# A change to a kernel

A Trainium2 kernel in raw Bass. Each change is traced through the code before it is run; then its result is given, and at the end why.

## The inputs

From the reference program:

~~~python
kernel_name = 'mk_seq_postln_d2_jaxref_r8_29ec37'
~~~

The reference program's inputs, by name, type and shape:

~~~text
L0_attn_resid_pre: float32 [8, 256, 128]
L0_attn_W_Q: float32 [16, 128, 64]
L0_attn_b_Q: float32 [16, 64]
L0_attn_W_K: float32 [16, 128, 64]
L0_attn_b_K: float32 [16, 64]
L0_attn_W_V: float32 [16, 128, 64]
L0_attn_b_V: float32 [16, 64]
L0_attn_W_O: float32 [16, 64, 128]
L0_attn_b_O: float32 [128]
L0_attn_ln1_w: float32 [128]
L0_attn_ln1_b: float32 [128]
L0_attn_ln2_w: float32 [128]
L0_attn_ln2_b: float32 [128]
L0_ffn_Wr: float32 [128, 16]
L0_ffn_br: float32 [16]
L0_ffn_W1: float32 [16, 128, 256]
L0_ffn_b1: float32 [16, 256]
L0_ffn_W2: float32 [16, 256, 128]
L0_ffn_b2: float32 [16, 128]
L1_attn_W1: float32 [1, 128]
L1_attn_b1: float32 [128]
L1_attn_W2: float32 [256, 128]
L1_ffn_wqkv: float32 [2, 128, 1536]
L1_ffn_q_scale: float32 [2, 64]
L1_ffn_k_scale: float32 [2, 64]
L1_ffn_wo: float32 [2, 512, 128]
L1_ffn_ln_g: float32 [2, 128]
L1_ffn_ln_b: float32 [2, 128]
L1_ffn_w1: float32 [2, 128, 682]
L1_ffn_b1: float32 [2, 682]
L1_ffn_w2: float32 [2, 341, 128]
L1_ffn_b2: float32 [2, 128]
~~~

## The kernel

This version passes the check below. Parts that the changes do not touch are left out, as marked.

~~~python
import concourse.bass as bass
from concourse import mybir
from contextlib import ExitStack
F32 = mybir.dt.float32
BF16 = mybir.dt.bfloat16
I32 = mybir.dt.int32
ALU = mybir.AluOpType
ACT = mybir.ActivationFunctionType
AX = mybir.AxisListType
P = 128
D = 128
B, S = 8, 256
TB = S // P
NT = B * TB
CH = 4
NC = NT // CH
EPS = 1e-5
H0, DH = 16, 64
PAIRS0 = H0 // 2
SLOTS = B * PAIRS0
WCOLS = 3 * P + 2
NE, HE = 16, 256
KE = HE // P
LAYERS, H1, WIN = 2, 8, 64
INNER = H1 * DH
PAIRS1 = H1 // 2
HID = 341
FCH = [(0, 128), (128, 128), (256, HID - 256)]
SCRATCH = 11264
NEG = -1e30
R_BQ, R_BK, R_BV, R_BO, R_LN1W, R_LN1B, R_CB1 = 0, 8, 16, 24, 25, 26, 27
R_B1, R_LV = 28, 60
LV = 8
FREE = 1
def build_program(nc, A, out):
    with ExitStack() as ctx:
        def sb(name, shape, dt=F32):
            return ctx.enter_context(nc.sbuf_tensor(name, shape, dt))
        def sem(name):
            return ctx.enter_context(nc.semaphore(name))
        psum = ctx.enter_context(nc.psum_tensor("psum", [P, 8, 512], F32))
        def bank(k):
            return psum[:, k, :]
        ident = sb("ident", [P, P])
        identb = sb("identb", [P, P], BF16)
        causal = sb("causal", [P, P])
# ... lines 47 to 53 left out
        vrows = [sb(f"vrows{i}", [P, P]) for i in range(2)]
        vec = sb("vec", [P, P])
        bo_all = sb("bo_all", [P, D])
        w_qkv0 = sb("w_qkv0", [P, PAIRS0, WCOLS])
        w_o0 = sb("w_o0", [P, PAIRS0, D])
        ln2w = sb("ln2w", [P, D])
        ln2b = sb("ln2b", [P, D])
        w_r = sb("w_r", [P, NE])
        br = sb("br", [P, NE])
        b2e = sb("b2e", [NE, D])
        w1c = sb("w1c", [P, D])
        w2c = sb("w2c", [P, 2, D])
# ... lines 66 to 71 left out
        tab = sb("tab", [P, 4, TB, DH])
        qks = sb("qks", [P, 2, LAYERS, DH])
        rot = sb("rot", [P, LAYERS, 4, TB, DH])
        stream = sb("stream", [P, 3 * NT, D])
        x3 = stream[:, 0:NT, :]
        acc = stream[:, NT:2 * NT, :]
        x0 = stream[:, 2 * NT:3 * NT, :]
        x5 = x0
        big = sb("big", [P, SLOTS * S])
        zT = big[:, :].rearrange("p (g n) -> p g n", n=S)
# ... lines 82 to 88 left out
        def carve(which, dims, dt=F32):
# ... lines 90 to 94 left out
            assert at[which] <= (SLOTS * S, SCRATCH)[which], (which, at)
# ... lines 96 to 98 left out
        def from_scratch(*dims):
            return carve(1, dims)
        xT = sb("xT", [P, NT * P])
        comb = sb("comb", [P, NT, NE])
# ... lines 103 to 106 left out
        x_in = sem("x_in")
        w_in = sem("w_in")
        rows_zero = sem("rows_zero")
        rows_in = [sem(f"rows_in{i}") for i in range(2)]
        qkv_in, wo_in, bias_in = sem("qkv_in"), sem("wo_in"), sem("bias_in")
        const_ready = sem("const_ready")
        vec_ps = sem("vec_ps")
        vec_ready = sem("vec_ready")
        bo_ps = sem("bo_ps")
        phase_done = sem("phase_done")
        def apart(eng):
            eng.wait_ge(const_ready, 1)
        def c_count(c, which):
            return min(2 * c + 3, 2 * NC) if which else max(2 * c, 1)
        def end_phase(eng, n):
            eng.drain().then_inc(phase_done, 1)
            eng.wait_ge(phase_done, 4 * n)
        a_var, a_rstd, a_xn, a_tr, a_xt = (sem(f"a_{n}") for n in ("var", "rstd", "xn", "tr", "xt"))
        xn = x3
        bv_wide = acc[:, 0:PAIRS0, :]
        bv_ready = sem("bv_ready")
        bo_ready = sem("bo_ready")
# ... lines 129 to 161 stand in the diff
        lg = from_scratch(NT, NE)
        ex = from_scratch(NT, NE)
        rmax = from_scratch(NT)
        rsum = from_scratch(NT)
        m8 = from_scratch(NT, 8)
        top2 = from_scratch(NT, 8)
        rest = from_scratch(NT, NE)
        combT = [from_scratch(CH * P)[0:NE] for i in range(2)]
        (c_x0, c_top, c_o, c_mid, c_u, c_var, c_rstd, c_x1, c_xtps, c_xt, c_lg, c_sub, c_exp, c_comb,
         c_two, c_ctps, c_ct, c_yb, c_acc) = (sem(f"c_{n}") for n in (
             "x0", "top", "o", "mid", "u", "var", "rstd", "x1", "xtps", "xt", "lg", "sub", "exp",
# ... lines 173 to 175 left out
        w2e = [sb(f"w2e{i}", [P, KE, D]) for i in range(2)]
        gE = [from_scratch(KE, CH * P) for i in range(2)]
        b1x = [from_scratch(KE) for i in range(2)]
        we_in = [sem(f"we_in{i}") for i in range(2)]
        u_ready, g_ready, y_ready, acc_done = (sem(n) for n in ("u_ready", "g_ready", "y_ready", "acc_done"))
# ... lines 181 to 183 left out
        x2 = [from_big(TB, D) for _ in range(4)]
        sqj = two(from_big, TB, D)
# ... lines 186 to 188 left out
        nrm = two(from_big, TB, D)
# ... lines 190 to 194 left out
        (e_var, e_rstd, e_x2, e_ssq, e_mq, e_rn, e_nrm, e_xnps, e_xn, e_sim, e_rel, e_ctr, e_zb, e_log, e_sp,
         e_o, e_y, e_yvar, e_yrstd, e_x3) = (sem(f"e_{n}") for n in (
             "var", "rstd", "x2", "ssq", "mq", "rn", "nrm", "xnps", "xn", "sim", "rel", "ctr", "zb", "log",
             "sp", "o", "y", "yvar", "yrstd", "x3"))
# ... lines 199 to 206 left out
        t1 = two(from_big, INNER)
        t2 = two(from_big, INNER)
        qk = [two(from_big, 2 * INNER) for _ in range(2)]
# ... lines 210 to 225 left out
        xm = two(from_scratch, TB, D)
        hn = from_scratch(TB, D)
# ... lines 228 to 230 left out
        UNITS = LAYERS * B
        (f_xc, f_xT, f_hT, f_qk, f_sq, f_rot, f_add, f_ss, f_rk, f_kn, f_rq, f_rq8, f_vps, f_v, f_tr, f_trs,
         f_s, f_nb, f_e, f_p, f_t, f_pt0, f_pt1, f_z, f_zsb, f_wo, f_xm, f_sh, f_var, f_rstd, f_hn,
         f_h2ps, f_h2, f_g, f_a, f_gl, f_hg, f_w2, f_x, f_zero, f_wqk, f_wv, f_wwo, f_wf1, f_wf2) = (
             sem(f"f_{n}") for n in (
                 "xc", "xT", "hT", "qk", "sq", "rot", "add", "ss", "rk", "kn", "rq", "rq8", "vps", "v", "tr",
                 "trs", "s", "nb", "e", "p", "t", "pt0", "pt1", "z", "zsb", "wo", "xm", "sh", "var", "rstd",
                 "hn", "h2ps", "h2", "g", "a", "gl", "hg", "w2", "x", "zero", "wqk", "wv", "wwo", "wf1", "wf2"))
        layer_in = sem("layer_in")
        h_var, h_rstd, h_out = sem("h_var"), sem("h_rstd"), sem("h_out")
        def live(m):
            return not isinstance(m, int) or 0 <= m < UNITS
        def hidden_bank(half_, c):
            return bank(7)[0:FCH[c][1], c * S:(c + 1) * S] if c < 2 else bank(6)[0:FCH[c][1], half_ * S:(half_ + 1) * S]
        def layer1_load(load, la, parts):
            if "qk" in parts:
                load(wqkv1[:, 0:2 * INNER], A["L1_ffn_wqkv"][la, :, 0:2 * INNER])
            if "v" in parts:
                load(wqkv1[:, 2 * INNER:], A["L1_ffn_wqkv"][la, :, 2 * INNER:])
            if "o" in parts:
                load(wo1[:], A["L1_ffn_wo"][la].rearrange("(a p) d -> p a d", p=P))
            if "f1" in parts:
                load(wf1[:], A["L1_ffn_w1"][la])
            if "f2" in parts:
# ... lines 255 to 263 stand in the diff
            full = (2, UNITS - 4)
            for n in range(-3, full[0]):
                step(n, n % 2)
            with eng.Fori(0, (full[1] - full[0]) // 2) as i:
                for s in range(2):
                    step(i * 2 + (full[0] + s), s)
            for n in range(full[1], UNITS + 2):
                step(n, n % 2)
                if after:
                    after(n - full[1])
# ... lines 274 to 276 left out
        out_sem = sem("out_sem")
# ... lines 278 to 280 left out
        def _(sp_):
            sp_.dma_start(x0[:], A["L0_attn_resid_pre"].rearrange("b (t p) d -> p (b t) d", p=P)).then_inc(x_in, 16)
            sp_.wait_ge(rows_zero, 1)
            for r, src_ in ((R_LN1W, one("L0_attn_ln1_w")), (R_LN1B, one("L0_attn_ln1_b")), (R_CB1, one("L1_attn_b1"))):
                sp_.dma_start(vrows[0][r:r + 1, :], src_).then_inc(rows_in[0], 16)
            for r, name in ((R_BQ, "Q"), (R_BK, "K"), (R_BV, "V")):
                sp_.dma_start(vrows[0][r:r + PAIRS0, :], A[f"L0_attn_b_{name}"].rearrange("(a two) k -> a (two k)", two=2)
                              ).then_inc(rows_in[0], 16)
            for j, name in enumerate("QKV"):
                for h in range(2):
                    o = j * P + h * DH
                    sp_.dma_start(w_qkv0[:, :, o:o + DH],
                                  A[f"L0_attn_W_{name}"].rearrange("(a two) d k -> two d a k", two=2)[h]).then_inc(qkv_in, 16)
            sp_.dma_start(w_o0[:], A["L0_attn_W_O"].rearrange("h k d -> (h k) d").rearrange("(a p) d -> p a d", p=P)
# ... lines 295 to 300 stand in the diff
                if later(g - 1):
                    sp_.wait_ge(b_v, g - 1)
                    sp_.wait_ge(b_qksb, g - 1)
                sp_.dma_start(wst[s][:], w_qkv0[:, a, :]).then_inc(staged[s], 16)
                sp_.dma_start(xst[s][:], xT[:, bass.ds(b * S, S)]).then_inc(staged[s], 16)
            for a in range(PAIRS0):
                stage(0, a, a, a % 2)
            with sp_.Fori(1, B) as b:
                with sp_.Fori(0, PAIRS0 // 2) as pp:
                    for s in range(2):
                        stage(b, pp * 2 + s, b * PAIRS0 + pp * 2 + s, s)
            for e in range(2):
                sp_.dma_start(w1e[e][:], A["L0_ffn_W1"][e]).then_inc(we_in[e], 16)
                sp_.dma_start(w2e[e][:], A["L0_ffn_W2"][e].rearrange("(k p) d -> p k d", p=P)).then_inc(we_in[e], 16)
            with sp_.Fori(1, NE // 2) as i:
                for e in range(2):
                    sp_.wait_ge(y_ready, i * (2 * NC) + ((e - 1) * NC + 2))
                    sp_.dma_start(w1e[e][:], A["L0_ffn_W1"][i * 2 + e]).then_inc(we_in[e], 16)
                    sp_.dma_start(w2e[e][:], A["L0_ffn_W2"][i * 2 + e].rearrange("(k p) d -> p k d", p=P)).then_inc(we_in[e], 16)
            sp_.wait_ge(phase_done, 16)
            sp_.dma_start(lv[:], vec[:, R_LV:R_LV + LV]).then_inc(layer_in, 16)
# ... lines 322 to 324 left out
            def second(dst, src_):
                sp_.dma_start(dst, src_).then_inc(layer_in, 16)
# ... lines 327 to 331 left out
            layer1_load(second, 1, ("qk",))
# ... lines 333 to 335 left out
            layer1_load(second, 1, ("v",))
# ... lines 337 to 348 left out
            layer1_load(second, 1, ("f2",))
# ... lines 350 to 357 left out
        def _(pool):
# ... lines 359 to 361 left out
            pool.memset(causal[:], 1.0)
# ... lines 363 to 369 left out
            pool.affine_select(out=causal[:], in_=causal[:], compare_op=ALU.is_ge, fill=0.0, base=0,
# ... lines 371 to 377 left out
            pool.affine_select(out=carry[:], in_=carry[:], compare_op=ALU.not_equal, fill=1.0,
                               base=-(P - 1), pattern=[[-1, P]], channel_multiplier=1)
            pool.drain()
            pool.affine_select(out=band0[:], in_=band0[:], compare_op=ALU.is_ge, fill=NEG, base=WIN,
                               pattern=[[0, 2], [1, P]], channel_multiplier=-1)
            pool.affine_select(out=band1[:], in_=band1[:], compare_op=ALU.is_ge, fill=NEG, base=0,
                               pattern=[[0, 2], [1, 192]], channel_multiplier=-1)
            pool.tensor_copy(identb[:], ident[:])
            pool.drain().then_inc(const_ready, 1)
            for c in range(NC):
# ... lines 388 to 426 stand in the diff
            def ln_rstd(c, which):
                k = 2 * (c % 2) + which
                pool.tensor_tensor(rstd[:, k, :], ve[:, k, :], mhalf[:, 0:CH], ALU.pow).then_inc(c_rstd, 1)
            for q in range(NC + 1):
                if q < NC:
                    pool.wait_ge(c_mid, q + 1)
                    pool.tensor_tensor(uC[q % 2], mid[q % 2], x0[:, q * CH:(q + 1) * CH, :], ALU.add).then_inc(c_u, 1)
                    pool.wait_ge(c_var, c_count(q, 0))
                    ln_rstd(q, 0)
# ... lines 436 to 438 left out
            for c in range(NC):
                y = acc[:, c * CH:(c + 1) * CH, :]
                pool.wait_ge(c_xtps, c + 1)
                pool.tensor_tensor(y, y, y, ALU.add).then_inc(c_two, 1)
# ... lines 443 to 470 left out
            half = mhalf[:].rearrange("p (t h) -> p t h", t=TB)
# ... lines 472 to 477 left out
            def add_rot(m, s, i):
# ... lines 479 to 482 left out
                pool.tensor_tensor(qk[s][t][:, j * INNER:(j + 1) * INNER], t1[i % 2], t2[i % 2],
                                   ALU.add).then_inc(f_add, 1)
            def inverse_norm(m, j):
                pool.wait_ge(f_ss, m * 2 + 2 - j)
                if j == 0 and later(m):
                    pool.wait_ge(f_rq8, m)
                o = rqk[:, :, j * H1:(j + 1) * H1]
                pool.tensor_tensor(o, ss[:, :, j * H1:(j + 1) * H1], half, ALU.pow).then_inc((f_rq, f_rk)[j], 1)
            def scale_keys(m, s):
                pool.drain()
                for t in range(TB):
                    kk = qk[s][t][:, INNER:].rearrange("p (h k) -> p h k", h=H1)
                    last = pool.tensor_tensor(kk, kk, rqk[:, t, H1:].unsqueeze(2).to_broadcast([P, H1, DH]), ALU.mult)
                last.then_inc(f_kn, 1)
# ... lines 497 to 509 left out
            def end_rstd1(k):
                if k % 2 == 0:
                    return
                c = k // 2
                pool.wait_ge(h_var, c + 1)
                pool.tensor_tensor(rstd[:, 2 + c % 2, :], ve[:, 2 + c % 2, :], mhalf[:, 0:CH],
                                   ALU.pow).then_inc(h_rstd, 1)
            run_steps(pool, step, end_rstd1)
        @block.scalar
        def _(act):
# ... lines 520 to 526 stand in the diff
            for c in range(NC):
                act.wait_ge(a_tr, c + 1)
# ... lines 529 to 551 stand in the diff
                act.wait_ge(b_t0, g + 1)
# ... lines 553 to 567 stand in the diff
            act.wait_ge(vec_ps, 2)
            act.activation(vec[:, R_B1:P], bank(0)[:, R_B1:P], ACT.Copy).then_inc(vec_ready, 1)
            act.sem_inc(g_ready, 2)
            for c in range(NC):
                act.wait_ge(c_xtps, c + 1)
                act.activation(xT[:, c * CH * P:(c + 1) * CH * P], bank(4 + c % 2), ACT.Copy).then_inc(c_xt, 1)
            act.wait_ge(c_sub, 1)
            act.activation(ex[:], lg[:], ACT.Exp).then_inc(c_exp, 1)
            def gelu(n, u, e):
                if u % NC == 0:
                    act.activation(b1x[u // NC], vec[:, bass.ds(e * KE + R_B1, KE)], ACT.Copy)
# ... lines 579 to 581 left out
                for kt in range(KE):
                    last = act.activation(gE[u % 2][:, kt, :], bank(2 * (u % 2) + kt), ACT.Gelu,
                                          bias=b1x[u // NC][:, kt:kt + 1])
                last.then_inc(g_ready, 1)
            def comb_out(c):
# ... lines 587 to 589 left out
                act.activation(combT[c % 2], bank(6)[0:NE, :], ACT.Copy).then_inc(c_ct, 1)
            with act.Fori(0, NE // 2 - 1) as i:
                for u in range(2 * NC):
                    gelu(i * 2 * NC + u, u, i * 2 + u // NC)
            for u in range(2 * NC):
                gelu((NE // 2 - 1) * 2 * NC + u, u, NE - 2 + u // NC)
# ... lines 596 to 599 left out
            def squares(b):
                act.wait_ge(e_x2, b + 1)
                for t in range(TB):
                    last = act.activation(sqj[b % 2][:, t, :], x2[b % 4][:, t, :], ACT.Square,
                                          accum_out=ssq[b % 2][:, t:t + 1])
                last.then_inc(e_ssq, 1)
            def turned_out0(b):
# ... lines 607 to 609 left out
                act.activation(xnT[b % 4][:], bank(b % 2), ACT.Copy).then_inc(e_xn, 1)
# ... lines 611 to 613 left out
            def counter_out(b):
# ... lines 615 to 624 left out
                act.activation(a, a, ACT.Ln, bias=onecol[:]).then_inc(e_log, 1)
# ... lines 626 to 633 left out
            def shift_in(m, s):
# ... lines 635 to 638 left out
                act.activation(hT[s][64:P, 1:S], bank(5)[64:P, 0:S - 1], ACT.Copy).then_inc(f_hT, 1)
# ... lines 640 to 644 left out
            def value_out(m, s, t):
# ... lines 646 to 648 left out
                act.activation(v1[s][:, t, :], bank(4 + t), ACT.Copy).then_inc(f_v, 1)
            def turned_out(m, s, u):
# ... lines 651 to 653 left out
                src = bank(5).rearrange("p (a n) -> p a n", a=2)
                a = 2 * (u // 2)
                if u % 2:
                    act.activation(q1T[s][:, a:a + 2, :], src, ACT.Copy).then_inc(f_trs, 1)
                else:
                    act.activation(k1Z[s][0:64, a:a + 2, 0, :], src[0:64], ACT.Copy)
                    act.activation(k1Z[s][64:P, a:a + 2, 1, :], src[64:P], ACT.Copy).then_inc(f_trs, 1)
            def expo(m, s, a):
# ... lines 662 to 665 left out
                for t in range(TB):
                    for h in range(2):
                        if t == 0:
                            o, src = p0[k][:, h, :], bank(0)[:, h * P:(h + 1) * P]
                        else:
                            o, src = p1[k][:, h, WIN:S], bank(1)[:, h * 192:(h + 1) * 192]
                        last = act.activation(o, src, ACT.Exp, bias=nb1[k][:, t, h:h + 1],
                                              scale=rq8[s][:, t, 2 * a + h:2 * a + h + 1],
                                              accum_out=sm1[k][:, t, h:h + 1])
                last.then_inc(f_e, 1)
            def probs_out(m, a):
                act.wait_ge(f_t, m * 4 + a + 1)
                act.activation(pt1[0][:], bank(2)[:, 0:3 * P], ACT.Copy).then_inc(f_pt0, 1)
            def z_out(m, s, a):
                act.wait_ge(f_z, m * 4 + a + 1)
                if later(m - 1):
                    act.wait_ge(f_wo, m - 1)
                act.activation(oT1[s][:, a, :], bank(2)[:, 0:S], ACT.Copy).then_inc(f_zsb, 1)
            def normed_out(m):
                act.wait_ge(f_wf1, m + 1)
                act.wait_ge(f_h2ps, m + 1)
                act.activation(h2T[:], bank(6)[:, 0:S], ACT.Identity,
                               scale=lv[:, 0:1], bias=lv[:, 1:2]).then_inc(f_h2, 1)
            def gelus(m):
# ... lines 690 to 692 left out
                for c, (o, w) in enumerate(FCH):
                    last = act.activation(gl[0:w, c, :], hidden_bank(1, c), ACT.Gelu, bias=lv[0:w, 5 + c:6 + c])
                last.then_inc(f_gl, 1)
            def step(n, s):
                if live(n + 2): square(n + 2, 0)
                if live(n): probs_out(n, 0)
                if live(n): expo(n, s, 1)
                if live(n + 1): value_out(n + 1, 1 - s, 0)
                if live(n): z_out(n, s, 0)
                if live(n + 1): value_out(n + 1, 1 - s, 1)
                if live(n): expo(n, s, 2)
                if live(n): probs_out(n, 1)
                if live(n + 1): turned_out(n + 1, 1 - s, 0)
                if live(n + 2): square(n + 2, 1)
                if live(n): z_out(n, s, 1)
# ... lines 708 to 711 left out
                if live(n): probs_out(n, 2)
                if live(n + 2): square(n + 2, 2)
                if live(n - 1): gelus(n - 1)
                if live(n): z_out(n, s, 2)
                if live(n + 1): turned_out(n + 1, 1 - s, 2)
                if live(n + 2): square(n + 2, 3)
                if live(n): probs_out(n, 3)
                if live(n + 1): expo(n + 1, 1 - s, 0)
                if live(n): z_out(n, s, 3)
# ... lines 721 to 723 left out
        def _(pe):
            pe.wait_ge(const_ready, 1)
            pe.wait_ge(rows_in[0], 16 * N_ROWS[0])
            pe.transpose(bank(7)[:, 0:P], vrows[0][:], ident[:]).then_inc(vec_ps, 1)
            for c in range(NC):
                pe.wait_ge(a_xn, c + 1)
                for t in range(CH):
                    mm = pe.transpose(bank(c)[:, t * P:(t + 1) * P], xn[:, c * CH + t, :], ident[:])
                mm.then_inc(a_tr, 1)
            end_phase(pe, 1)
            pe.wait_ge(bv_ready, 1)
            pe.wait_ge(wo_in, 16)
            for a in range(PAIRS0):
# ... lines 737 to 743 stand in the diff
                    pe.wait_ge(b_qksb, g)
                for j in range(2):
                    mm = pe.matmul(bank(6)[:, j * S:(j + 1) * S], wst[s][:, j * P:(j + 1) * P], xst[s][:],
                                   start=True, stop=True)
                mm.then_inc(b_qk, 1)
# ... lines 749 to 754 stand in the diff
                mm.then_inc(b_v, 1)
            def scores(g, s):
# ... lines 757 to 797 stand in the diff
                        mm = pe.matmul(bank(6 + c % 2)[:, t * P:(t + 1) * P], zT[:, b * PAIRS0 + a, o:o + P],
                                       w_o0[:, a, :], start=(a == 0), stop=(a == PAIRS0 - 1))
                mm.then_inc(c_o, 1)
            run_slots(pe, slot)
            attn_out0(0)
            attn_out0(1)
            end_phase(pe, 2)
            def turn_x1(c):
                pe.wait_ge(c_x1, c + 1)
                if c >= 2:
# ... lines 808 to 811 left out
            pe.wait_ge(rows_in[1], 16 * N_ROWS[1])
            pe.transpose(bank(0)[:, 0:P], vrows[1][:], ident[:]).then_inc(vec_ps, 1)
            pe.wait_ge(w_in, 16 * N_W)
            for c in range(2, NC):
                attn_out0(c)
            def logits(c):
                pe.wait_ge(c_xt, c + 1)
                for t in range(c * CH, (c + 1) * CH):
                    mm = pe.matmul(bank(2)[:, t * NE:(t + 1) * NE], xT[:, t * P:(t + 1) * P], w_r[:],
# ... lines 821 to 827 left out
            def turn_comb(c):
# ... lines 829 to 831 left out
                for t in range(CH):
                    mm = pe.transpose(bank(6)[0:NE, t * P:(t + 1) * P], comb[:, c * CH + t, :], ident[:])
# ... lines 834 to 937 left out
            def project_v(m, s, t):
                if t == 0:
                    pe.wait_ge(f_wv, m + 1)
                    pe.wait_ge(f_rot, m * 4 + (5 if live(m + 1) else 4))
                else:
                    if later(m):
                        pe.wait_ge(f_trs, m * 4)
                    else:
                        pe.wait_ge(f_hT, m + 2)
                pe.matmul(bank(4 + t), hT[s][:, t * P:(t + 1) * P], wqkv1[:, 2 * INNER:],
                          start=True, stop=True).then_inc(f_vps, 1)
# ... lines 949 to 1074 left out
        def _(dve):
            def ln_stats(src, n, k, ready):
                for t in range(n):
                    dve.bn_stats(st[:, k, t, :], src(t))
# ... lines 1079 to 1082 left out
                dve.tensor_scalar(ve[:, k, 0:n], mv[:, k, 0:n, 1], EPS, None, ALU.add).then_inc(ready, 1)
            def ln_apply(dst, src, n, k):
                for t in range(n):
                    last = dve.tensor_scalar(dst(t), src(t), mv[:, k, t, 0:1], rstd[:, k, t:t + 1],
                                             ALU.subtract, ALU.mult)
                return last
            for i in range(2):
                dve.memset(vrows[i][:], 0.0).then_inc(rows_zero, 1)
            dve.wait_ge(x_in, 16)
            for c in range(NC + 1):
                if c < NC:
                    ln_stats(lambda t: x0[:, c * CH + t, :], CH, c, a_var)
                if c:
                    dve.wait_ge(a_rstd, c)
                    ln_apply(lambda t: xn[:, (c - 1) * CH + t, :], lambda t: x0[:, (c - 1) * CH + t, :], CH,
# ... lines 1098 to 1144 stand in the diff
            for la in range(LAYERS):
                for j in range(2):
                    for t in range(TB):
                        dve.tensor_tensor(rot[:, la, 2 * j, t, :], tab[:, 2 * j, t, :], qks[:, j, la, :], ALU.mult)
                        for a, b_ in ((0, 32), (32, 0)):
                            dve.tensor_tensor(rot[:, la, 2 * j + 1, t, a:a + 32], tab[:, 2 * j + 1, t, a:a + 32],
                                              qks[:, j, la, b_:b_ + 32], ALU.mult)
            dve.wait_ge(c_x0, 1)
            def mid_stats(c):
                dve.wait_ge(c_o, c + 1)
                dve.tensor_tensor(mid[c % 2], bank(6 + c % 2).rearrange("p (t d) -> p t d", t=CH),
                                  x3[:, c * CH:(c + 1) * CH, :], ALU.add)
                dve.drain().then_inc(c_mid, 1)
                ln_stats(lambda t: mid[c % 2][:, t, :], CH, 2 * (c % 2), c_var)
            def post_stats(c):
# ... lines 1160 to 1163 left out
                dve.tensor_tensor(y, y, ln2w[:].unsqueeze(1).to_broadcast([P, CH, D]), ALU.mult)
                dve.drain()
                dve.wait_ge(c_u, c + 1)
                dve.tensor_tensor(y, y, uC[c % 2], ALU.add)
# ... lines 1168 to 1181 left out
            bc = lambda v: v.unsqueeze(2).to_broadcast([P, NT, NE])
# ... lines 1183 to 1210 left out
            dve.tensor_tensor(comb[:], rest[:], bc(rsum[:]), ALU.mult).then_inc(c_comb, 1)
# ... lines 1212 to 1223 left out
            for u in range(2 * NC):
                e = NE - 2 + u // NC
                add_expert((NE // 2 - 1) * 2 * NC + u, u, slice(e, e + 1))
                if 1 <= u <= NC:
                    y = acc[:, (u - 1) * CH:u * CH, :].rearrange("p t d -> p (t d)")
                    dve.wait_ge(c_yb, u)
                    dve.tensor_tensor(y, y, bank(7), ALU.add).then_inc(c_acc, 1)
# ... lines 1231 to 1240 left out
            def unit_rows(b):
# ... lines 1242 to 1244 left out
                for t in range(TB):
                    last = dve.tensor_scalar(nrm[b % 2][:, t, :], x2[b % 4][:, t, :], rn[b % 2][:, t:t + 1], None, ALU.mult)
                last.then_inc(e_nrm, 1)
            def softplus(b):
# ... lines 1249 to 1251 left out
                dve.scalar_tensor_tensor(sp[b % 2][:], zb[b % 2][:], 0.0, az[b % 2][:], ALU.max, ALU.add).then_inc(e_sp, 1)
# ... lines 1253 to 1258 left out
            def end_apply(b):
                dve.wait_ge(e_yrstd, b + 1)
                ln_apply(lambda t: x3[:, b * TB + t, :], lambda t: x2[b % 4][:, t, :], TB, 2 + b % 2).then_inc(e_x3, 1)
# ... lines 1262 to 1273 left out
            def rotate(m, i):
# ... lines 1275 to 1282 left out
                src = o3(bank(4))
# ... lines 1284 to 1288 left out
                dve.tensor_tensor(o2[:, :, 32:64], src[:, :, 0:32], cb[:, :, 32:64], ALU.mult).then_inc(f_rot, 1)
# ... lines 1290 to 1293 left out
            def query_scales(m, s):
                dve.wait_ge(f_rq, m + 1)
                dve.tensor_scalar(rq8[s][:], rqk[:, :, 0:H1], 8.0, None, ALU.mult)
                dve.tensor_scalar(nrq8[s][:], rqk[:, :, 0:H1], -8.0, None, ALU.mult).then_inc(f_rq8, 1)
            def neg_max(m, s, a):
                k = a % 2
                dve.wait_ge(f_s, m * 4 + a + 1)
                dve.tensor_reduce(mx1[k][:, 0, :], bank(0)[:, 0:2 * P].rearrange("p (h n) -> p h n", h=2), AX.X, ALU.max)
                dve.tensor_reduce(mx1[k][:, 1, :], bank(1)[:, 0:384].rearrange("p (h n) -> p h n", h=2), AX.X, ALU.max)
                dve.drain()
                dve.tensor_tensor(nb1[k][:], mx1[k][:], nrq8[s][:, :, 2 * a:2 * a + 2], ALU.mult).then_inc(f_nb, 1)
            def normalise1(m, a):
# ... lines 1306 to 1309 left out
                for h in range(2):
                    dve.tensor_scalar(p0[k][:, h, :], p0[k][:, h, :], rs1[k][:, 0, h:h + 1], None, ALU.mult)
                    last = dve.tensor_scalar(p1[k][:, h, WIN:S], p1[k][:, h, WIN:S], rs1[k][:, 1, h:h + 1], None, ALU.mult)
                last.then_inc(f_p, 1)
            def probs_out(m, a):
                dve.wait_ge(f_t, m * 4 + a + 1)
                dve.tensor_copy(pt1[1][:], bank(3)[:, 0:3 * P]).then_inc(f_pt1, 1)
            def residual_mid(m, s):
                dve.wait_ge(f_wo, m + 1)
                dve.tensor_tensor(xm[s][:], stream[:, bass.ds(m * TB, TB), :],
                                  bank(6)[:, 0:S].rearrange("p (t d) -> p t d", t=TB), ALU.add).then_inc(f_xm, 1)
            def residual_out(m, s):
                dve.wait_ge(f_w2, m + 1)
                dve.tensor_tensor(stream[:, bass.ds(m * TB + NT, TB), :], xm[s][:],
                                  bank(7)[:, 0:S].rearrange("p (t d) -> p t d", t=TB), ALU.add).then_inc(f_x, 1)
# ... lines 1325 to 1331 left out
            def gate(m):
# ... lines 1333 to 1335 left out
                for c, (o, w) in enumerate(FCH):
                    last = dve.scalar_tensor_tensor(hg[0:w, c, :], hidden_bank(0, c), lv[0:w, 2 + c:3 + c],
                                                    gl[0:w, c, :], ALU.add, ALU.mult)
                last.then_inc(f_hg, 1)
# ... lines 1340 to 1380 left out
def rotary_tables():
    import numpy as np
    half = np.arange(0, DH, 2, dtype=np.float32)
# ... lines 1384 to 1388 left out
    scale = (base[None, :] ** power[:, None]).astype(np.float32)
# ... lines 1390 to 1394 left out
def kernel(**inputs):
# ... lines 1396 to 1399 left out
    arrays, A = {}, {}
    for name in _INS + ["tables"]:
        a = rotary_tables() if name == "tables" else np.ascontiguousarray(inputs[name])
        arrays[f"in_{name}"] = a
        A[name] = nc.dram_tensor(f"in_{name}", a.shape, mybir.dt.from_np(a.dtype), kind="ExternalInput").ap()
# ... lines 1405 to 1408 left out
~~~

## The check

Each version is built for the chip and then run in the instruction-level simulator with its race detector on. The run must end, and the outputs must be finite and agree with the reference within bounds. A version can fail by a data race, a semaphore race, a deadlock, NaN or inf, wrong values, a read of memory that it has not written, or a refusal by the build. The simulator fills memory that was never written with NaN and refuses most reads of bytes that still belong to an earlier tile. The race detector takes semaphore waits and drains, with what follows from them, as order. Queue order serves between TensorE's matmuls and transposes, except in the row-tile case below; on another engine it does not order a compute instruction's write after an earlier compute instruction's read, whatever the distance. It also counts as data races, when nothing orders them, two engines on one PSUM bank and 32-partition quadrant, reads included; two matmuls from different row tiles of one tiling mode into one bank and quadrant; and two Pool instructions in which different Q7 cores both read or both write the same 16 partitions, the cores being counted from each operand's start partition. A wait on an engine's compute instruction covers its earlier compute instructions. Most reads of SBUF or PSUM bytes last written under another tensor's name are refused, padding included.

## Change 1, to the kernel above

~~~diff
--- before.py
+++ after.py
@@ -129,33 +129,32 @@
         wst = [from_scratch(WCOLS) for i in range(2)]
         xst = [from_scratch(S) for i in range(2)]
         qT = [from_scratch(S) for i in range(2)]
-        kZ = [from_scratch(2, S) for i in range(2)]
-        vS = [from_scratch(TB, P) for i in range(2)]
+        kT = [from_scratch(S) for i in range(2)]
+        vS = [from_scratch(TB, P) for i in range(4)]
         pr = [from_scratch(TB, 2, S) for i in range(2)]
         pt = [from_scratch(TB * S) for i in range(2)]
-        mx = from_scratch(4)
         nb = [from_scratch(4) for i in range(2)]
         sm = [from_scratch(4) for i in range(2)]
-        rs = from_scratch(4)
+        rs = [from_scratch(2, 2) for i in range(2)]
         staged = [sem(f"b_staged{i}") for i in range(2)]
-        (b_zero, b_qk, b_qksb, b_v, b_vsb, b_s, b_nb, b_e, b_p, b_t0, b_t1, b_pt0, b_pt1, b_z, b_zsb) = (
-            sem(f"b_{n}") for n in ("zero", "qk", "qksb", "v", "vsb", "s", "nb", "e", "p", "t0", "t1",
+        (b_zero, b_qk, b_qksb, b_v, b_vsb, b_s, b_nb, b_e, b_r, b_p, b_t0, b_t1, b_pt0, b_pt1, b_z, b_zsb) = (
+            sem(f"b_{n}") for n in ("zero", "qk", "qksb", "v", "vsb", "s", "nb", "e", "r", "p", "t0", "t1",
                                     "pt0", "pt1", "z", "zsb"))
-        def score_bank(s, t):
-            return bank(2 * s + t)
+        def scores_of(s):
+            return psum[:, 2 * s:2 * s + 2, :]
         def slot_live(g):
             return not isinstance(g, int) or 0 <= g < SLOTS
         def later(count):
             return not isinstance(count, int) or count > 0
         def run_slots(eng, slot):
-            full = (2, SLOTS - 4)
+            full = (2, SLOTS - 6)
             for g in range(-3, full[0]):
-                slot(g, g % 2, g // 2)
-            with eng.Fori(0, (full[1] - full[0]) // 2) as i:
-                for s in range(2):
-                    slot(i * 2 + (full[0] + s), s, i + full[0] // 2)
-            for g in range(full[1], SLOTS):
-                slot(g, g % 2, g // 2)
+                slot(g, g % 4, g // 2)
+            with eng.Fori(0, (full[1] - full[0]) // 4) as i:
+                for k in range(full[0], full[0] + 4):
+                    slot(i * 4 + k, k % 4, i * 2 + k // 2)
+            for g in range(full[1], SLOTS + 1):
+                slot(g, g % 4, g // 2)
         at[1] = 0
         mid = [from_scratch(CH, D) for i in range(2)]
         uC = [from_scratch(CH, D) for i in range(2)]
@@ -255,9 +254,6 @@
                 load(wf2[:, 0:2, :], A["L1_ffn_w2"][la, 0:256, :].rearrange("(c p) d -> p c d", p=P))
                 load(wf2[0:HID - 256, 2, :], A["L1_ffn_w2"][la, 256:HID, :])
                 load(wf2[HID - 256:HID - 255, 2, :], A["L1_ffn_b2"][la:la + 1, :])
-        def load(dst, src):
-            sp_.dma_start(dst, src).then_inc(w_in, 16)
-            n[0] += 1
         def one(name):
             return A[name].rearrange("(a d) -> a d", a=1)
         def run_steps(eng, step, after=None):
@@ -295,6 +291,30 @@
                           ).then_inc(wo_in, 16)
             sp_.dma_start(bo_all[:], A["L0_attn_b_O"].partition_broadcast(P)).then_inc(bias_in, 16)
             sp_.dma_start(ln2b[:], A["L0_attn_ln2_b"].partition_broadcast(P)).then_inc(bias_in, 16)
+            sp_.wait_ge(rows_zero, 2)
+            def rows(r, n, src, w=P):
+                sp_.dma_start(vrows[1][r:r + n, 0:w], src).then_inc(rows_in[1], 16)
+            rows(R_B1, NE * KE, A["L0_ffn_b1"].rearrange("e (k p) -> (e k) p", p=P))
+            for la in range(LAYERS):
+                rows(R_LV + LV * la, 1, A["L1_ffn_ln_g"][la:la + 1, :])
+                rows(R_LV + LV * la + 1, 1, A["L1_ffn_ln_b"][la:la + 1, :])
+                for half in range(2):
+                    for c, (o, w) in enumerate(FCH):
+                        rows(R_LV + LV * la + 2 + 3 * half + c, 1,
+                             A["L1_ffn_b1"][la:la + 1, half * HID + o:half * HID + o + w], w)
+            def load(dst, src):
+                sp_.dma_start(dst, src).then_inc(w_in, 16)
+            load(ln2w[:], A["L0_attn_ln2_w"].partition_broadcast(P))
+            load(w_r[:], A["L0_ffn_Wr"])
+            load(br[:], A["L0_ffn_br"].partition_broadcast(P))
+            load(b2e[:], A["L0_ffn_b2"])
+            load(w1c[:], A["L1_attn_W1"].rearrange("a d -> (a d)").partition_broadcast(P))
+            load(w2c[:], A["L1_attn_W2"].rearrange("(a p) d -> p a d", p=P))
+            load(tab[:], A["tables"].rearrange("j (t p) k -> p j t k", p=P))
+            for j, name in enumerate(("q", "k")):
+                load(qks[:, j], A[f"L1_ffn_{name}_scale"].rearrange("a b -> (a b)").partition_broadcast(P)
+                     .rearrange("p (a b) -> p a b", a=LAYERS))
+            layer1_load(load, 0, ("qk", "v", "o", "f1", "f2"))
             sp_.wait_ge(phase_done, 4)
             sp_.wait_ge(qkv_in, 6 * 16)
             def stage(b, a, g, s):
@@ -388,39 +408,33 @@
                 pool.wait_ge(a_var, c + 1)
                 pool.tensor_tensor(rstd[:, c, :], ve[:, c, :], mhalf[:, 0:CH], ALU.pow).then_inc(a_rstd, 1)
             end_phase(pool, 1)
-            for s in range(2):
-                pool.memset(kZ[s][64:P, 0, :], 0.0)
-                pool.memset(kZ[s][0:64, 1, :], 0.0)
-            pool.drain().then_inc(b_zero, 1)
-            def rows(r, n, src, w=P):
-                pool.dma_start(vrows[1][r:r + n, 0:w], src).then_inc(rows_in[1], 16)
-            rows(R_B1, NE * KE, A["L0_ffn_b1"].rearrange("e (k p) -> (e k) p", p=P))
-            for la in range(LAYERS):
-                rows(R_LV + LV * la, 1, A["L1_ffn_ln_g"][la:la + 1, :])
-                rows(R_LV + LV * la + 1, 1, A["L1_ffn_ln_b"][la:la + 1, :])
-                for half in range(2):
-                    for c, (o, w) in enumerate(FCH):
-                        rows(R_LV + LV * la + 2 + 3 * half + c, 1,
-                             A["L1_ffn_b1"][la:la + 1, half * HID + o:half * HID + o + w], w)
-            def load(dst, src):
-                pool.dma_start(dst, src).then_inc(w_in, 16)
-            load(ln2w[:], A["L0_attn_ln2_w"].partition_broadcast(P))
-            load(w_r[:], A["L0_ffn_Wr"])
-            load(br[:], A["L0_ffn_br"].partition_broadcast(P))
-            load(b2e[:], A["L0_ffn_b2"])
-            load(w1c[:], A["L1_attn_W1"].rearrange("a d -> (a d)").partition_broadcast(P))
-            load(w2c[:], A["L1_attn_W2"].rearrange("(a p) d -> p a d", p=P))
-            load(tab[:], A["tables"].rearrange("j (t p) k -> p j t k", p=P))
-            for j, name in enumerate(("q", "k")):
-                load(qks[:, j], A[f"L1_ffn_{name}_scale"].rearrange("a b -> (a b)").partition_broadcast(P)
-                     .rearrange("p (a b) -> p a b", a=LAYERS))
-            layer1_load(load, 0, ("qk", "v", "o", "f1", "f2"))
             pool.wait_ge(bo_ready, 1)
             pool.wait_ge(bias_in, 32)
-            pool.tensor_tensor(x3, x0, bo_all[:].unsqueeze(1).to_broadcast([P, NT, D]), ALU.add)
-            pool.drain()
-            pool.tensor_tensor(x0, x0, ln2b[:].unsqueeze(1).to_broadcast([P, NT, D]), ALU.add)
-            pool.drain().then_inc(c_x0, 1)
+            def bias_add(c):
+                y = x0[:, c * CH:(c + 1) * CH, :]
+                pool.tensor_tensor(x3[:, c * CH:(c + 1) * CH, :], y, bo_all[:].unsqueeze(1).to_broadcast([P, CH, D]),
+                                   ALU.add)
+            def ln2_add(c):
+                y = x0[:, c * CH:(c + 1) * CH, :]
+                return pool.tensor_tensor(y, y, ln2b[:].unsqueeze(1).to_broadcast([P, CH, D]), ALU.add)
+            def normalise(g, s, t):
+                pool.wait_ge(b_r, g * 2 + t + 1)
+                pool.tensor_tensor(pr[s][:, t], pr[s][:, t], rs[s][:, t, :].unsqueeze(2).to_broadcast([P, 2, S]),
+                                   ALU.mult).then_inc(b_p, 1)
+            def slot(g, r, h):
+                s = r % 2
+                if isinstance(g, int) and g in (-3, -2):
+                    bias_add(2 * g + 6)
+                    bias_add(2 * g + 7)
+                    pool.drain()
+                if slot_live(g + 1): normalise(g + 1, 1 - s, 0)
+                if slot_live(g + 1): normalise(g + 1, 1 - s, 1)
+                if isinstance(g, int) and g in (-1, 0, 1):
+                    ln2_add(g + 1)
+                if isinstance(g, int) and g == SLOTS - 1:
+                    ln2_add(NC - 1)
+                    pool.drain().then_inc(c_x0, 1)
+            run_slots(pool, slot)
             end_phase(pool, 2)
             pool.memset(top2[:], -1.0)
             pool.drain().then_inc(c_top, 1)
@@ -520,7 +534,7 @@
             act.wait_ge(vec_ps, 1)
             act.activation(vec[:, 0:R_B1], bank(7)[:, 0:R_B1], ACT.Copy)
             act.drain()
-            act.activation(w_qkv0[:, :, 3 * P], vec[:, R_BQ:R_BQ + PAIRS0], ACT.Copy)
+            act.activation(w_qkv0[:, :, 3 * P], vec[:, R_BQ:R_BQ + PAIRS0], ACT.Copy, scale=DH ** -0.5)
             act.activation(w_qkv0[:, :, 3 * P + 1], vec[:, R_BK:R_BK + PAIRS0], ACT.Copy)
             act.activation(bv_wide, vec[:, R_BV:R_BV + PAIRS0].unsqueeze(2).to_broadcast([P, PAIRS0, P]),
                            ACT.Copy).then_inc(bv_ready, 1)
@@ -529,23 +543,21 @@
                 act.activation(xT[:, c * CH * P:(c + 1) * CH * P], bank(c), ACT.Identity,
                                scale=vec[:, R_LN1W:R_LN1W + 1], bias=vec[:, R_LN1B:R_LN1B + 1])
             end_phase(act, 1)
-            act.wait_ge(b_zero, 2)
             def qk_out(g, s):
                 act.wait_ge(b_qk, g + 1)
                 if later(g - 1):
                     act.wait_ge(b_s, g - 1)
-                act.activation(qT[s][:], bank(6)[:, 0:S], ACT.Identity, bias=wst[s][:, 3 * P:3 * P + 1])
-                act.activation(kZ[s][0:64, 0, :], bank(6)[0:64, S:2 * S], ACT.Identity,
-                               bias=wst[s][0:64, 3 * P + 1:3 * P + 2])
-                act.activation(kZ[s][64:P, 1, :], bank(6)[64:P, S:2 * S], ACT.Identity,
-                               bias=wst[s][64:P, 3 * P + 1:3 * P + 2]).then_inc(b_qksb, 1)
+                act.activation(qT[s][:], bank(6)[:, 0:S], ACT.Identity, bias=wst[s][:, 3 * P:3 * P + 1],
+                               scale=DH ** -0.5)
+                act.activation(kT[s][:], bank(6)[:, S:2 * S], ACT.Identity,
+                               bias=wst[s][:, 3 * P + 1:3 * P + 2]).then_inc(b_qksb, 1)
             def expo(g, s, t):
                 act.wait_ge(b_nb, g + 1)
                 if later(g - 1):
                     act.wait_ge(b_t1, g - 1)
                 for h in range(2):
-                    last = act.activation(pr[s][:, t, h, :], score_bank(s, t)[:, h * S:(h + 1) * S], ACT.Exp,
-                                          bias=nb[s][:, 2 * t + h:2 * t + h + 1], scale=DH ** -0.5,
+                    last = act.activation(pr[s][:, t, h, :], scores_of(s)[:, h, t * S:(t + 1) * S], ACT.Exp,
+                                          bias=nb[s][:, 2 * t + h:2 * t + h + 1],
                                           accum_out=sm[s][:, 2 * t + h:2 * t + h + 1])
                 last.then_inc(b_e, 1)
             def probs_out(g):
@@ -553,15 +565,11 @@
                 if later(g):
                     act.wait_ge(b_z, g)
                 act.activation(pt[0][:], bank(4), ACT.Copy).then_inc(b_pt0, 1)
-            def z_out(g):
-                act.wait_ge(b_z, g + 1)
-                apart(act)
-                act.activation(zT[:, g, :], bank(4)[:, 0:S], ACT.Copy).then_inc(b_zsb, 1)
-            def slot(g, s, h):
-                if slot_live(g): probs_out(g)
+            def slot(g, r, h):
+                s = r % 2
                 if slot_live(g + 1): expo(g + 1, 1 - s, 0)
                 if slot_live(g + 1): expo(g + 1, 1 - s, 1)
-                if slot_live(g): z_out(g)
+                if slot_live(g): probs_out(g)
                 if slot_live(g + 3): qk_out(g + 3, 1 - s)
             run_slots(act, slot)
             end_phase(act, 2)
@@ -737,7 +745,7 @@
                 mm = pe.matmul(bank(5)[:, 0:D], bv_wide[:, a, :], w_o0[:, a, :],
                                start=(a == 0), stop=(a == PAIRS0 - 1))
             mm.then_inc(bo_ps, 1)
-            pe.wait_ge(b_zero, 2)
+            pe.wait_ge(b_zero, 1)
             def project(g, s, turn):
                 pe.wait_ge(staged[s], (turn + 1) * 32)
                 if later(g):
@@ -749,6 +757,8 @@
             def project_v(g, s):
                 if later(g):
                     pe.wait_ge(b_vsb, g)
+                if later(g - 2):
+                    pe.wait_ge(b_zsb, g - 2)
                 for t in range(TB):
                     mm = pe.matmul(bank(7)[:, t * P:(t + 1) * P], xst[s][:, t * P:(t + 1) * P],
                                    wst[s][:, 2 * P:3 * P], start=True, stop=True)
@@ -757,41 +767,42 @@
                 pe.wait_ge(b_qksb, g + 1)
                 if later(g - 1):
                     pe.wait_ge(b_e, g * 2 - 2)
-                pe.matmul(score_bank(s, 0).rearrange("p (h n) -> p h n", h=2)[:, :, 0:P], qT[s][:, 0:P],
-                          kZ[s][:, :, 0:P], start=True, stop=True)
-                pe.matmul(score_bank(s, 1), qT[s][:, P:S], kZ[s][:].rearrange("p h n -> p (h n)"),
-                          start=True, stop=True).then_inc(b_s, 1)
+                for t in range(TB):
+                    for h in range(2):
+                        mm = pe.matmul(scores_of(s)[:, h, t * S:t * S + (t + 1) * P],
+                                       qT[s][h * DH:(h + 1) * DH, t * P:(t + 1) * P],
+                                       kT[s][h * DH:(h + 1) * DH, 0:(t + 1) * P], start=True, stop=True)
+                mm.then_inc(b_s, 1)
             def turn_probs(g, s, h):
-                pe.wait_ge(b_p, g + 1)
-                if later(g):
-                    pe.wait_ge(b_zsb, g)
+                pe.wait_ge(b_p, g * 2 + 2)
                 for kt in range(TB):
                     for t in range(TB):
                         mm = pe.transpose(bank(4 + h)[:, kt * S + t * P:kt * S + (t + 1) * P],
                                           pr[s][:, t, h, kt * P:(kt + 1) * P], ident[:])
                 mm.then_inc((b_t0, b_t1)[h], 1)
-            def values(g, s):
+            def values(g, r):
                 pe.wait_ge(b_pt0, g + 1)
                 pe.wait_ge(b_pt1, g + 1)
-                pe.wait_ge(b_vsb, g + 1)
+                pe.wait_ge(b_vsb, min(g + 3, SLOTS) if isinstance(g, int) else g + 3)
                 for kt in range(TB):
                     for h in range(2):
-                        mm = pe.matmul(bank(4)[h * 64:(h + 1) * 64, 0:S], vS[s][:, kt, h * 64:(h + 1) * 64],
+                        mm = pe.matmul(bank(7)[h * 64:(h + 1) * 64, S:2 * S], vS[r][:, kt, h * 64:(h + 1) * 64],
                                        pt[h][:, kt * S:(kt + 1) * S], start=(kt == 0), stop=(kt == TB - 1))
                 mm.then_inc(b_z, 1)
-            def slot(g, s, h):
+            def slot(g, r, h):
+                s = r % 2
                 if slot_live(g): turn_probs(g, s, 0)
                 if slot_live(g): turn_probs(g, s, 1)
                 if slot_live(g + 2): scores(g + 2, s)
-                if slot_live(g): values(g, s)
+                if slot_live(g + 2): project_v(g + 2, s)
                 if slot_live(g + 3): project(g + 3, 1 - s, h + (3 + s) // 2)
-                if slot_live(g + 2): project_v(g + 2, s)
+                if slot_live(g): values(g, r)
             def attn_out0(c):
                 if c >= 2:
                     pe.wait_ge(c_mid, c - 1)
                 else:
-                    pe.wait_ge((b_qksb, b_vsb)[c], SLOTS)
-                    pe.wait_ge(b_zsb, (c + 1) * CH // TB * PAIRS0)
+                    pe.wait_ge(b_qksb, SLOTS)
+                    pe.wait_ge(b_zsb, (CH // TB * PAIRS0, SLOTS)[c])
                 for t in range(CH):
                     b, o = (c * CH + t) // TB, (t % TB) * P
                     for a in range(PAIRS0):
@@ -1098,47 +1109,49 @@
                              c - 1).then_inc(a_xn, 1)
             end_phase(dve, 1)
             for s in range(2):
-                dve.memset(score_bank(s, 0).rearrange("p (h n) -> p h n", h=2)[:, :, P:S], 0.0)
+                dve.memset(scores_of(s)[:, :, P:S], 0.0)
             dve.drain().then_inc(b_zero, 1)
             dve.wait_ge(bias_in, 32)
             dve.wait_ge(bo_ps, 1)
             dve.tensor_tensor(bo_all[:], bo_all[:], bank(5)[:, 0:D], ALU.add).then_inc(bo_ready, 1)
-            mask = causal[:].unsqueeze(1).to_broadcast([P, 2, P])
-            def neg_max(g, s):
-                dve.wait_ge(b_s, g + 1)
-                s0, s1 = (score_bank(s, t).rearrange("p (h n) -> p h n", h=2) for t in range(TB))
-                dve.tensor_tensor(s0[:, :, 0:P], s0[:, :, 0:P], mask, ALU.mult)
-                dve.tensor_tensor(s1[:, :, P:S], s1[:, :, P:S], mask, ALU.mult)
-                dve.drain()
-                dve.tensor_reduce(mx[:, 0:2], s0[:, :, 0:P], AX.X, ALU.max)
-                dve.tensor_reduce(mx[:, 2:4], s1, AX.X, ALU.max)
-                dve.drain()
-                dve.tensor_scalar(nb[s][:, 0:2], mx[:, 0:2], -DH ** -0.5, 0.0, ALU.mult, ALU.min)
-                dve.tensor_scalar(nb[s][:, 2:4], mx[:, 2:4], -DH ** -0.5, None, ALU.mult).then_inc(b_nb, 1)
-            def normalise(g, s):
-                dve.wait_ge(b_e, g * 2 + 2)
-                dve.reciprocal(rs[:], sm[s][:])
-                dve.drain()
-                for t in range(TB):
-                    for h in range(2):
-                        last = dve.tensor_scalar(pr[s][:, t, h, :], pr[s][:, t, h, :], rs[:, 2 * t + h:2 * t + h + 1],
-                                                 None, ALU.mult)
-                last.then_inc(b_p, 1)
+            mask = causal[:].unsqueeze(1).unsqueeze(1).to_broadcast([P, 2, 2, P])
+            def z_out(g):
+                dve.wait_ge(b_z, g + 1)
+                apart(dve)
+                dve.tensor_copy(zT[:, g, :], bank(7)[:, S:2 * S]).then_inc(b_zsb, 1)
+            def inverse_sums(g, s, t):
+                dve.wait_ge(b_e, g * 2 + t + 1)
+                if later(g - 1):
+                    dve.wait_ge(b_p, g * 2 - 2)
+                dve.reciprocal(rs[s][:, t, :], sm[s][:, 2 * t:2 * t + 2]).then_inc(b_r, 1)
             def probs_out(g):
                 dve.wait_ge(b_t1, g + 1)
                 if later(g):
                     dve.wait_ge(b_z, g)
                 dve.tensor_copy(pt[1][:], bank(5)).then_inc(b_pt1, 1)
-            def v_out(g, s):
+            def mask_scores(g, s):
+                dve.wait_ge(b_s, g + 1)
+                diagonal = scores_of(s).rearrange("p h (b n) -> p h b n", n=P)[:, :, 0:4:3, :]
+                dve.tensor_tensor(diagonal, diagonal, mask, ALU.mult)
+                dve.drain()
+            def neg_max(g, s):
+                dve.tensor_reduce(nb[s][:, 0:2], scores_of(s)[:, :, 0:P + 1], AX.X, ALU.max, negate=True)
+                dve.tensor_reduce(nb[s][:, 2:4], scores_of(s)[:, :, S:2 * S], AX.X, ALU.max,
+                                  negate=True).then_inc(b_nb, 1)
+            def v_out(g, r):
                 dve.wait_ge(b_v, g + 1)
-                if later(g - 1):
-                    dve.wait_ge(b_z, g - 1)
-                dve.tensor_copy(vS[s][:].rearrange("p t n -> p (t n)"), bank(7)[:, 0:S]).then_inc(b_vsb, 1)
-            def slot(g, s, h):
+                if later(g - 3):
+                    dve.wait_ge(b_z, g - 3)
+                dve.tensor_copy(vS[r][:].rearrange("p t n -> p (t n)"), bank(7)[:, 0:S]).then_inc(b_vsb, 1)
+            def slot(g, r, h):
+                s = r % 2
+                if slot_live(g - 1): z_out(g - 1)
+                if slot_live(g + 1): inverse_sums(g + 1, 1 - s, 0)
                 if slot_live(g): probs_out(g)
-                if slot_live(g + 1): normalise(g + 1, 1 - s)
+                if slot_live(g + 2): mask_scores(g + 2, s)
+                if slot_live(g + 1): inverse_sums(g + 1, 1 - s, 1)
+                if slot_live(g + 2): v_out(g + 2, (r + 2) % 4)
                 if slot_live(g + 2): neg_max(g + 2, s)
-                if slot_live(g + 2): v_out(g + 2, s)
             run_slots(dve, slot)
             end_phase(dve, 2)
             dve.wait_ge(w_in, 16 * N_W)
~~~

### Trace

1. Hunks in order.
 - Scratch carve: `kZ`→`kT`, `vS` 2→4 buffers, `mx` gone, `rs` doubled, new semaphore `b_r`, `scores_of(s)` = banks 2s and 2s+1, `run_slots` unrolled by 4 with tail to slot 64.
 - Outer `load` removed.
 - SP: `rows` and `load` DMAs (`rows_in[1]`, `w_in`) move here from Pool.
 - Pool: memsets and DMAs removed; `bias_add`, `ln2_add`, `normalise` in slots.
 - ACT: scaled bQ column; `qk_out` to `qT`, `kT`; `expo` without scale; `z_out` leaves.
 - PE: `b_zero` wait 2→1, K=64 score matmuls, `values` into bank 7 columns 256:512, new waits, new order, `attn_out0` waits.
 - DVE: `z_out`, `inverse_sums`, `mask_scores`, negated `neg_max`, `v_out` with four buffers.

2. Loop trips. SLOTS = 64 and `full = (2, 58)`. The prologue is g = -3..1; the Fori makes 56/4 = 14 trips with k = 2..5, so g = 2..57; the tail is 58..64. `i * 2 + k // 2` equals g//2. Python gives -3 % 4 = 1, so s = r % 2 is still g's parity. `project(g + 3, 1 - s, h + (3 + s) // 2)` at g = -3 gives turn -2+2 = 0, at g = -2 it gives -1+1 = 0. Slot 64 runs only `z_out(63)` on DVE. The scratch sum is 772+512+512+512+1024+2048+1024+24 = 6428 of 11264 elements.

3. SP DMAs. Are the vrows[1] zeros overwritten in order? `sp_.wait_ge(rows_zero, 2)` covers both DVE memsets. PE waits for the full `16 * N_ROWS[1]` and `16 * N_W`; the same calls are made in the same number. Could HWDGE refuse a cast? The Trainium skill's DMA page ties casts to the Pool queue. The printed destinations are F32, and `second` already loads parts of the layer-1 tiles from SP. Those tiles' declarations are left out, so an early alias of theirs cannot be excluded here. The `tab` source has j and t at uniform stride 128*64, so they merge. The removed outer `load` named `sp_`, unbound at that scope, so no working call used it.

4. `b_zero`. Pool's increment is gone with the kZ memsets; DVE's drain gives 1, PE waits for 1, and ACT's wait for 2 is removed. Closed. kT needs no zeros, because each head contracts over its own 64 partitions.

5. Scores. t=0 writes columns 0:128, t=1 writes 256:512, in bank 2s+h. The memset owns 128:256 of the banks. Do two row tiles meet in one bank? Head h reads partitions 64h.. and writes only bank 2s+h, so each bank sees one row tile, in every slot. `start=True` clears written bits, not data (PSUM page of the Trainium skill), so the zeros survive. The last matmul's `b_s` covers the earlier ones. Reuse: `scores(g)` waits for `b_e` ≥ 2g-2, which is both expos of g-2; these followed `b_nb`, so DVE is out of the bank as well.

6. Mask and maximum. Blocks 0:4:3 of 128 columns are 0 and 3: keys 0..127 for t=0, keys 128..255 for t=1. The operand has three free dims (2, 2, 128), one PSUM input and one SBUF input; that fits the three 3-D patterns. A drain precedes the reductions. t=0 reduces 0:129, column 128 being a zero, which replaces the old `min(…, 0)`. t=1 takes all 256. The scale: Identity gives q*scale + bias, and the bias column is scaled by the same 1/8, so scores are prescaled and `expo` correctly drops its scale. `negate=True` gives -max directly. Values agree with the old form.

7. Softmax buffers. `expo(g,t)` makes `b_e` 2g+t+1; `inverse_sums` waits for exactly that and makes `b_r` 2g+t+1; `normalise` waits for that and makes `b_p`; `turn_probs` waits for 2g+2. Overwrite of rs[s]: `b_p` ≥ 2g-2 means Pool has finished g-2. Overwrite of pr[s] and sm[s]: `b_t1` ≥ g-1 means turn_probs(g-2) finished, itself after `b_p`, itself after `b_r`. Overwrite of nb[s]: through `b_s` and `b_e`. Pool works in SBUF only, every operand starting at partition 0.

8. Bank 7 is shared by `project_v`/`v_out` and `values`/`z_out`. Can `values(g)` write while DVE reads? It waits for `b_vsb` ≥ g+3, so v_out(g+2), the latest projection, is out. `project_v(g+2)` waits for `b_zsb` ≥ g, so z_out(g-1) is out. The tail is the suspicious place: at g = 62 and 63 no `project_v` runs. Does values(63) meet z_out(62)? values(63) waits for `b_pt1` ≥ 64, from DVE `probs_out(63)` in slot 63, queued behind `z_out(62)`; a wait covers earlier instructions. The `b_vsb` target is capped at 64. Closed. Accumulation kt=0 to kt=1 has no other `start` in the same quadrants between.

9. vS: `v_out(g)` writes vS[g%4], last read by values(g-4), and waits for `b_z` ≥ g-3. Correct. Banks 4 and 5: turn_probs(g) lost its `b_zsb` wait, but values(g-1) ahead of it on PE waited for `b_pt0` and `b_pt1` ≥ g, and bank 4 no longer holds z. Bank 6: `project` waits for `b_qksb` ≥ g.

10. Deadlock in slot g. DVE starts with z_out(g-1), needing values(g-1), which needs v_out(g+1) of DVE slot g-1. inv(g+1,0) needs expo(g+1,0), the first item of ACT slot g, whose `b_nb` came in DVE slot g-1. mask(g+2) needs scores(g+2), after turn_probs(g), which needs Pool's normalise(g) from slot g-1. v_out(g+2) needs project_v(g+2), whose `b_zsb` came from the top of this DVE slot. values(g) comes last on PE, after all that feeds v_out(g+2). ACT probs_out(g) needs only turn_probs(g) and values(g-1). qk_out(g+3) needs project(g+3), ahead of values(g). No cycle. In the first trips, values(0) waits for `b_vsb` 3, and v_out(2) runs in DVE slot 0 after project_v(2), which has no `b_zsb` wait. Closed.

11. Pool residual. `bias_add` handles c = 0,1 at g = -3 and 2,3 at -2, each followed by a drain; `ln2_add` does c = 0,1,2 at -1,0,1 and c = 3 at 63, with `c_x0` on a drain. DVE waits for `c_x0`. `bo_ready` precedes the first read of `bo_all`, and end_phase 1 has ended readers of xn.

12. `attn_out0(0)` in bank 6 waits for `b_qksb` 64 and `b_zsb` 16, its two batches. `attn_out0(1)` in bank 7 waits for `b_zsb` 64, so the last z_out is out; v_out(63) was earlier on DVE.

13. No fault followed from the printed lines. The riskiest new access is values(63) into bank 7 beside z_out(62); `pe.wait_ge(b_pt1, g + 1)` closes it. What remains is the unseen declarations of the early-loaded tiles and the builder's taking of `negate` and of scale on Copy. A pass is forecast.

Verdict before the run: it passes the check (chance of passing: 85 in 100).

### Result

The version passed the check. It also gave the right result on a Trainium2 chip.

## Why change 1 passed

A near version failed with a data race:

~~~text
PsumBankConflict: PSUM bank conflict (core 0): PE WRITE(psum) and the earlier DVE READ(psum) both use PSUM bank 7, partitions 0-31, and nothing orders them: the earlier instruction is DVE instruction #59 and engine PE is only synchronized with DVE instructions through #56.
Prior Instruction I-4352 : DVE TensorCopy wait:S[b_v]>=1 out=[dt.float32@scratch_set+2308:[[11264, 128], [1, 256]]] in=[dt.float32@psum_set+3584:[[4096, 128], [1, 256]]]  update:S[b_vsb]++1
[cut]
~~~

From that version to this one (the hunks that bear on the fault; 7 others are left out):

~~~diff
--- before.py
+++ after.py
@@ -131,5 +131,5 @@
         qT = [from_scratch(S) for i in range(2)]
         kT = [from_scratch(S) for i in range(2)]
-        vS = [from_scratch(TB, P) for i in range(2)]
+        vS = [from_scratch(TB, P) for i in range(4)]
         pr = [from_scratch(TB, 2, S) for i in range(2)]
         pt = [from_scratch(TB * S) for i in range(2)]
@@ -754,4 +756,6 @@
                 mm.then_inc(b_qk, 1)
             def project_v(g, s):
+                if later(g):
+                    pe.wait_ge(b_vsb, g)
                 if later(g - 2):
                     pe.wait_ge(b_zsb, g - 2)
@@ -1134,10 +1139,11 @@
                 dve.tensor_reduce(nb[s][:, 2:4], scores_of(s)[:, :, S:2 * S], AX.X, ALU.max,
                                   negate=True).then_inc(b_nb, 1)
-            def v_out(g, s):
+            def v_out(g, r):
                 dve.wait_ge(b_v, g + 1)
-                if later(g - 1):
-                    dve.wait_ge(b_z, g - 1)
-                dve.tensor_copy(vS[s][:].rearrange("p t n -> p (t n)"), bank(7)[:, 0:S]).then_inc(b_vsb, 1)
-            def slot(g, s, h):
+                if later(g - 3):
+                    dve.wait_ge(b_z, g - 3)
+                dve.tensor_copy(vS[r][:].rearrange("p t n -> p (t n)"), bank(7)[:, 0:S]).then_inc(b_vsb, 1)
+            def slot(g, r, h):
+                s = r % 2
                 if slot_live(g - 1): z_out(g - 1)
                 if slot_live(g + 1): inverse_sums(g + 1, 1 - s, 0)
~~~

The easiest place to break is the left half of bank 7. `project_v` writes columns 0 to 255 there for every slot and DVE's `v_out` copies them out. `pe.wait_ge(b_vsb, g)` under `if later(g)` keeps `project_v(g)` behind `v_out(g-1)`.

The near version lacks that wait. Its message names the DVE copy waiting for `b_v` ≥ 1 and incrementing `b_vsb`. Scratch offset 2308 is `vS[0]` (772 + 3·512), so this is `v_out(0)`. The PE write is unnamed; likely it is `project_v(1)`. Its `b_zsb` wait is skipped because `later(-1)` is false. The bank rule is in the message, and the PSUM page states it too: PE and DVE on one bank and quadrant must be ordered.

The diff also changes the depth of `vS`; the message does not report on that. `values(g)` waits for `b_vsb` up to g+3. With two buffers, `v_out(2)` waited for `b_z` ≥ 1, which is `values(0)`. Beside this version's `values(0)`, which waits for `v_out(2)`, that would be a cycle (the near version's `values` is not printed). With four, `dve.wait_ge(b_z, g - 3)` makes `v_out(4)` the first to wait, for `values(0)`, and `values(0)` needs only `v_out(2)`.

The trace in hindsight. The forecast was right. 

Steps 8 to 10 carried it: bank 7, the four `vS` buffers and the cycle check. The trace's numbers recount correctly: tail 58 to 64 and 6428 scratch elements in step 2, `b_z` ≥ g-3 in step 9. But step 8 covered `values` against `v_out` and `project_v` against `z_out`, and did not quote the `b_vsb` wait inside `project_v`, the line the near run shows to be essential. Step 13 named a different bank 7 pair as riskiest.

Step 3 left the tile declarations open and step 13 left `negate` and the scale on Copy open; the result settles these for this version, in the simulator and, by the stated result, on the chip.

To carry over. When matmul output and its copy-out share a PSUM bank and the work is reordered, check each producer against the previous copy from that bank, its own column half included, and check that the buffer depth does not close a cycle with a consumer that waits several copies ahead.
